# A change to a kernel

A Trainium2 kernel in Tile for eight cores. Each change is traced through the code before it is run; then its result is given, and at the end why.

## The inputs

From the reference program:

~~~python
kernel_name = 'mk_adaln_d1_jaxref_r8_4c51af'
~~~

The reference program's inputs, by name, type and shape, before any split over the cores:

~~~text
L0_attn_x: bfloat16 [1, 2048, 256]
L0_attn_in_proj_w: bfloat16 [1160, 256]
L0_attn_conv_w: bfloat16 [640, 4]
L0_attn_conv_b: bfloat16 [640]
L0_attn_dt_bias: bfloat16 [8]
L0_attn_A_log: bfloat16 [8]
L0_attn_D: bfloat16 [8]
L0_attn_norm_w: bfloat16 [512]
L0_attn_out_proj_w: bfloat16 [256, 512]
L0_ffn_router_w: bfloat16 [256, 64]
L0_ffn_router_bias: bfloat16 [64]
L0_ffn_wg: bfloat16 [64, 256, 64]
L0_ffn_wu: bfloat16 [64, 256, 64]
L0_ffn_wd: bfloat16 [64, 64, 256]
L0_ffn_swg: bfloat16 [2, 256, 256]
L0_ffn_swu: bfloat16 [2, 256, 256]
L0_ffn_swd: bfloat16 [2, 256, 256]
L0_c: bfloat16 [1, 256]
L0_wmod: bfloat16 [256, 1536]
~~~

## The kernel

This version passes the check below.

~~~python
import contextlib
import numpy as np
import ml_dtypes
import concourse.bass as bass
from concourse import mybir
from concourse.libnrt import PhysicalAddress
from concourse.replica_groups import get_dma_mask_from_physical, logical_to_physical_core_id
BF = mybir.dt.bfloat16
F32 = mybir.dt.float32
ACT = mybir.ActivationFunctionType
ALU = mybir.AluOpType
NC8 = 8
ALL = [list(range(NC8))]
def input_shard_spec():
    return {}
def _tables():
    i = np.arange(128)
    ident = np.eye(128, dtype=np.float32)
    U = (i[:, None] > i[None, :]).astype(np.float32)
    V = (i[:, None] <= i[None, :]).astype(np.float32)
    one = np.ones((128, 128), np.float32)
    dup = ident[:, 64:128]
    nhi = i % 16
    dm = (np.arange(16)[None, :] == nhi[:, None]).astype(np.float32)
    cb = np.concatenate([ident, dup, U, V, one, V, dm], axis=1).astype(ml_dtypes.bfloat16)
    core = np.zeros((NC8, 128, 130), np.float32)
    jj = i // 16
    for r in range(NC8):
        core[r, :, 0] = float(r > 0)
        core[r, :, 1] = (jj < r)
        for k in range(NC8):
            core[r, k, 2:130] = ((jj < k) & (k < r))
    return cb, core
def kernel(tc, ins, outs):
    nc = tc.nc
    cb_np, core_np = _tables()
    cb_d = nc.inline_tensor(cb_np, name="k_cb")
    core_d = nc.inline_tensor(core_np, name="k_core")
    out = outs[0]
    x_d = ins["L0_attn_x"]
    pools = []
    def mkpool(**kw):
        p = tc.tile_pool(**kw)
        pools.append(p)
        return p.__enter__()
    cst = mkpool(name="cst", bufs=1)
    wk = mkpool(name="wk", bufs=1)
    act_pool = mkpool(name="actp", bufs=14)
    sg_pool = mkpool(name="sgp", bufs=3)
    ps = mkpool(name="ps", bufs=6, space=bass.MemoryType.PSUM)
    pa = mkpool(name="pa", bufs=1, space=bass.MemoryType.PSUM)
    dr = mkpool(name="dr", bufs=1, space=bass.MemoryType.DRAM)
    def psum(shape, dt=F32):
        return ps.tile(shape, dt, tag="b", name="psb")
    V = nc.vector
    S = nc.scalar
    G = nc.gpsimd
    T = nc.tensor
    def mm(o, l, r, start, stop):
        return T.matmul(o, l, r, start=start, stop=stop)
    SY = nc.sync
    BID = mybir.EngineType
    stack = contextlib.ExitStack()
    stack.enter_context(tc.manual_schedule(engines={BID.PE, BID.DVE, BID.Activation, BID.SP, BID.Pool}))
    S.preload_act_table_set("natural_log_exp_and_others")
    cT = cst.tile([128, 2], BF, name="cT")
    S.dma_start(cT[:], ins["L0_c"][0, :].rearrange("(k p) -> p k", p=128))
    cw = cst.tile([128, 5, 4], BF, name="cw")
    S.dma_start(cw[:], ins["L0_attn_conv_w"][:, :].rearrange("(t p) k -> p t k", p=128))
    cbA = cst.tile([128, 192], BF, name="cbA")
    S.dma_start(cbA[:], cb_d[:, 0:192])
    ident = cbA[:, 0:128]
    identx = cbA[:, 0:192]
    wmod = cst.tile([128, 2, 1536], BF, name="wmod")
    wm_v = ins["L0_wmod"][:, :].rearrange("(k p) m -> p k m", p=128)
    win = cst.tile([128, 9, 256], BF, name="win")
    ipw = ins["L0_attn_in_proj_w"]
    pid = SY.partition_id()
    xt = wk.tile([128, 2, 256], BF, name="xt")
    SY.dma_start(xt[:], x_d[0, bass.ds(pid * 256, 256), :].rearrange("(t p) d -> p t d", p=128))
    xh = wk.tile([4, 256], BF, name="xh")
    SY.dma_start(xh[:], x_d[0, bass.ds((pid * 256 + 2044) % 2048, 4), :])
    SY.dma_start(win[:, 4:9, :], ipw[512:1152, :].rearrange("(t p) d -> p t d", p=128))
    wdtr = cst.tile([8, 256], BF, name="wdtr")
    SY.dma_start(wdtr[:], ipw[1152:1160, :])
    cbB = cst.tile([128, 528], BF, name="cbB")
    SY.dma_start(win[:, 0:4, :], ipw[0:512, :].rearrange("(t p) d -> p t d", p=128))
    SY.dma_start(cbB[:], cb_d[:, 192:720])
    Ub = cbB[:, 0:128]
    Vb = cbB[:, 128:256]
    dm = cbB[:, 512:528]
    onesb = cbB[:, 256:384]
    core = cst.tile([128, 130], F32, name="core")
    SY.dma_start(core[:], core_d[bass.ds(pid, 1), :, :].rearrange("a p c -> p (a c)"))
    flag = core[:, 0:1]
    valid = core[:, 1:2]
    sel = core[0:8, 2:130]
    SY.dma_start(wmod[:, :, 512:1536], wm_v[:, :, 512:1536])
    wor = cst.tile([128, 2, 512], BF, name="wor")
    SY.dma_start(wor[:], ins["L0_attn_out_proj_w"][:, :].rearrange("(t p) e -> p t e", p=128))
    rw = cst.tile([128, 2, 64], BF, name="rw")
    SY.dma_start(rw[:], ins["L0_ffn_router_w"][:, :].rearrange("(p k) e -> p k e", k=2))
    swg = cst.tile([128, 2, 2, 256], BF, name="swg")
    SY.dma_start(swg[:], ins["L0_ffn_swg"][:, :, :].rearrange("s (p k) h -> p s k h", k=2))
    swu = cst.tile([128, 2, 2, 256], BF, name="swu")
    SY.dma_start(swu[:], ins["L0_ffn_swu"][:, :, :].rearrange("s (p k) h -> p s k h", k=2))
    hv = cst.tile([128, 3, 8], BF, name="hv")
    G.dma_start(hv[:, 1, :], ins["L0_attn_A_log"][:].partition_broadcast(128))
    cbr = cst.tile([1, 640], BF, name="cbr")
    G.dma_start(cbr[:], ins["L0_attn_conv_b"][:].unsqueeze(0))
    G.dma_start(hv[:, 0, :], ins["L0_attn_dt_bias"][:].partition_broadcast(128))
    G.dma_start(wmod[:, :, 0:512], wm_v[:, :, 0:512])
    NCH = 8
    EC = 64 // NCH
    wgs, wus, wds = [], [], []
    for c in range(NCH):
        wgs.append(cst.tile([128, EC, 2, 64], BF, name=f"wg{c}"))
        wus.append(cst.tile([128, EC, 2, 64], BF, name=f"wu{c}"))
        wds.append(cst.tile([128, EC // 2, 256], BF, name=f"wd{c}"))
    def load_gu0(c):
        es = slice(c * EC, (c + 1) * EC)
        return [SY.dma_start(wgs[c][:], ins["L0_ffn_wg"][es, :, :].rearrange("e (p k) f -> p e k f", k=2))]
    def load_gu1(c):
        es = slice(c * EC, (c + 1) * EC)
        return [SY.dma_start(wus[c][:], ins["L0_ffn_wu"][es, :, :].rearrange("e (p k) f -> p e k f", k=2))]
    def load_gu(c):
        return load_gu0(c) + load_gu1(c)
    def load_d(c):
        es = slice(c * EC, (c + 1) * EC)
        return [SY.dma_start(wds[c][:], ins["L0_ffn_wd"][es, :, :].rearrange("(i a) f d -> (a f) i d", a=2))]
    acc = [pa.tile([128, 512], F32, name=f"acc{t}") for t in range(2)]
    warm = cst.tile([128, 512], BF, name="warm")
    V.memset(warm[:], 0.0)
    onesr_t = cst.tile([1, 128], BF, name="onesr_t")
    V.memset(onesr_t[:], 1.0)
    onesr = onesr_t[:]
    epsb = cst.tile([128, 2], F32, name="epsb")
    V.memset(epsb[:, 0:1], 1e-5)
    V.memset(epsb[:, 1:2], 1e-6)
    lw = wk.tile([128, 8, 112], BF, name="lw")
    V.memset(lw[:], 0.0)
    lw1 = wk.tile([128, 8, 112], BF, name="lw1")
    V.memset(lw1[:], 0.0)
    def dummy(n, cols=512):
        for _ in range(n):
            mm(acc[1][:, 0:cols], warm[:, 0:128], warm[:, 0:cols], True, True)
    def gated(d, name):
        tc.add_manual_dep(d.ins, name, mybir.DependencyInfo(mybir.DependencyClass.Sync, mybir.DependencyReason.DATA), reason="order")
    recvA = wk.tile([8, 8], F32, name="recvA")
    colA = tc.collective(replica_groups=ALL, shared_outs=[recvA[:]], sems=1)
    ccA = colA.__enter__()
    dummy(9)
    csl = cst.tile([128, 4, 2], F32, name="csl")
    S.activation(csl[:, 0, :], cT[:], ACT.Exp, scale=-1.0)
    V.tensor_scalar_add(csl[:, 1, :], csl[:, 0, :], 1.0)
    V.reciprocal(csl[:, 2, :], csl[:, 1, :])
    cs = cst.tile([128, 2], BF, name="cs")
    V.tensor_mul(cs[:], csl[:, 2, :], cT[:])
    csb = cst.tile([128, 2, 128], BF, name="csb")
    md = cst.tile([128, 12], F32, name="md")
    mdp = cst.tile([128, 4], F32, name="mdp")
    def modmm(m, mps):
        sec = m // 2
        for k in range(2):
            if sec in (3, 4):
                l = wmod[:, k, sec * 256 + (m % 2):(sec + 1) * 256:2]
            else:
                l = wmod[:, k, m * 128:(m + 1) * 128]
            mm(mps[:, m:m + 1], l, cs[:, k:k + 1], k == 0, k == 1)
    dg = cst.tile([128, 4, 4, 128], BF, name="dg")
    dgx = cst.tile([128, 4, 192], BF, name="dgx")
    cwf = cst.tile([128, 5, 4], F32, name="cwf")
    def mkdg(eng, ft, k):
        o, i = (dg[:, ft, k, :], ident) if ft < 4 else (dgx[:, k, :], identx)
        if eng is S:
            S.mul(o, i, cwf[:, ft, k:k + 1])
        else:
            eng.tensor_scalar_mul(o, i, cwf[:, ft, k:k + 1])
    V.tensor_copy(cwf[:], cw[:])
    for k in range(4):
        mkdg(V, 0, k)
    for k in range(4):
        mkdg(S, 1, k)
    for ft in (2, 3):
        for k in range(4):
            mkdg(G, ft, k)
    G.dma_start(hv[:, 2, :], ins["L0_attn_D"][:].partition_broadcast(128))
    nwT = cst.tile([128, 4], BF, name="nwT")
    G.dma_start(nwT[:], ins["L0_attn_norm_w"][:].rearrange("(t p) -> p t", p=128))
    rb = cst.tile([128, 64], BF, name="rb")
    G.dma_start(rb[:], ins["L0_ffn_router_bias"][:].partition_broadcast(128))
    G.tensor_copy(csb[:], cs[:].unsqueeze(2).to_broadcast([128, 2, 128]))
    An = cst.tile([128, 8], F32, name="An")
    S.activation(An[:], hv[:, 1, :], ACT.Exp)
    z = wk.tile([128, 2, 256], BF, name="z")
    zh = wk.tile([4, 256], BF, name="zh")
    st1 = wk.tile([128, 3, 6], F32, name="st1")
    ag1 = wk.tile([128, 3, 4], F32, name="ag1")
    winT = cst.tile([128, 2, 1160], BF, name="winT")
    wtp = [psum([128, 640], BF) for _ in range(2)]
    dummy(1)
    for kd in (1, 0):
        p = wtp[kd]
        for j, t in enumerate(range(4, 9)):
            T.transpose(p[:, j * 128:(j + 1) * 128], win[:, t, kd * 128:(kd + 1) * 128], ident)
    dummy(1)
    wdp = psum([128, 2, 8], BF)
    for kd in range(2):
        T.transpose(wdp[:, kd, :], wdtr[:, kd * 128:(kd + 1) * 128], ident[0:8, 0:8])
    V.bn_stats(st1[:, 0, :], xt[:, 0, :])
    V.bn_stats(st1[:, 1, :], xt[:, 1, :])
    V.bn_aggr(ag1[:, 0, 0:2], st1[:, 0, :])
    V.bn_aggr(ag1[:, 1, 0:2], st1[:, 1, :])
    V.bn_stats(st1[0:4, 2, :], xh[:])
    V.bn_aggr(ag1[0:4, 2, 0:2], st1[0:4, 2, :])
    S.activation(ag1[:, 0:2, 2], ag1[:, 0:2, 1], ACT.Ln, bias=epsb[:, 0:1])
    S.activation(ag1[:, 0:2, 3], ag1[:, 0:2, 2], ACT.Exp, scale=-0.5)
    S.activation(ag1[0:4, 2, 2:3], ag1[0:4, 2, 1:2], ACT.Ln, bias=epsb[0:4, 0:1])
    S.activation(ag1[0:4, 2, 3:4], ag1[0:4, 2, 2:3], ACT.Exp, scale=-0.5)
    V.tensor_copy(winT[:, 1, 512:1152], wtp[1][:])
    for t in range(2):
        V.tensor_scalar(z[:, t, :], xt[:, t, :], ag1[:, t, 0:1], ag1[:, t, 3:4], ALU.subtract, ALU.mult)
    V.tensor_scalar(zh[:], xh[:], ag1[0:4, 2, 0:1], ag1[0:4, 2, 3:4], ALU.subtract, ALU.mult)
    S.copy(winT[:, 0, 512:1152], wtp[0][:])
    hT = wk.tile([128, 2, 260], BF, name="hT")
    mps = psum([128, 12])
    for m in range(4):
        modmm(m, mps)
    dummy(1)
    hp_ = [psum([128, 260], BF) for _ in range(2)]
    for t in range(2):
        for kd in range(2):
            T.transpose(hp_[kd][:, 4 + t * 128:4 + (t + 1) * 128], z[:, t, kd * 128:(kd + 1) * 128], ident)
    for kd in range(2):
        T.transpose(hp_[kd][:, 0:4], zh[:, kd * 128:(kd + 1) * 128], ident[0:4, 0:4])
    gate_p = []
    def gateT(kd):
        p = psum([128, 512], BF)
        for t in range(4):
            T.transpose(p[:, t * 128:(t + 1) * 128], win[:, t, kd * 128:(kd + 1) * 128], ident)
        gate_p.append(p)
    for t in range(2):
        mm(acc[t][:], onesr, cbr[:, 0:512], True, False)
        gateT(t)
    V.tensor_scalar_add(mdp[:, 0:2], mps[:, 2:4], 1.0)
    V.tensor_copy(md[:, 0:4], mps[:, 0:4])
    V.tensor_copy(winT[:, :, 1152:1160], wdp[:])
    V.tensor_scalar(hT[:, 0, 0:260], hp_[0][:, 0:260], mdp[:, 0:1], md[:, 0:1], ALU.mult, ALU.add)
    S.activation(hT[:, 1, 0:260], hp_[1][:, 0:260], ACT.Identity, bias=md[:, 1:2], scale=mdp[:, 1:2])
    dps = psum([128, 2, 8])
    for t in range(2):
        for kd in range(2):
            mm(dps[:, t, :], hT[:, kd, 4 + t * 128:4 + (t + 1) * 128], winT[:, kd, 1152:1160], kd == 0, False)
        mm(dps[:, t, :], onesr, hv[0:1, 0, :], False, True)
    ub = wk.tile([128, 5, 260], BF, name="ub")
    up = {}
    def umm(ft):
        p = psum([128, 260])
        for kd in range(2):
            mm(p[:, 0:259], winT[:, kd, 512 + ft * 128:512 + (ft + 1) * 128], hT[:, kd, 1:260], kd == 0, kd == 1)
        up[ft] = p
    def uev(ft, eng):
        (S.copy if eng is S else V.tensor_copy)(ub[:, ft, 0:259], up[ft][:, 0:259])
    for ft in range(5):
        umm(ft)
    dtw = wk.tile([128, 6, 2, 8], F32, name="dtw")
    aH = wk.tile([128, 2, 8], BF, name="aH")
    S.activation(dtw[:, 1], dps[:], ACT.Abs)
    S.activation(dtw[:, 2], dtw[:, 1], ACT.Exp, scale=-1.0)
    S.activation(dtw[:, 3], dtw[:, 2], ACT.Ln, bias=1.0)
    for k in range(4):
        mkdg(V, 4, k)
    V.tensor_copy(winT[:, 0, 0:512], gate_p[0][:])
    V.tensor_copy(winT[:, 1, 0:512], gate_p[1][:])
    V.scalar_tensor_tensor(dtw[:, 4], dps[:], 0.0, dtw[:, 3], ALU.max, ALU.add)
    V.scalar_tensor_tensor(aH[:, 1::-1, :], dtw[:, 4], -1.0, An[:].unsqueeze(1).to_broadcast([128, 2, 8]), ALU.mult, ALU.mult)
    dt = dtw[:, 4]
    abf = aH[:, 1::-1, :]
    uev(0, S)
    uev(1, S)
    uev(2, S)
    uev(3, V)
    uev(4, V)
    def convx(t, fts):
        for ft in fts:
            for k in range(4):
                mm(acc[t][:, ft * 128:(ft + 1) * 128], ub[:, ft, t * 128 + k:t * 128 + k + 128], dg[:, ft, k, :], False, k == 3 and ft == 3)
    xs = wk.tile([128, 2, 512], BF, name="xs")
    xd = wk.tile([128, 2, 512], BF, name="xd")
    Bs = wk.tile([128, 2, 64], BF, name="Bs")
    eps_ = psum([128, 42])
    aHf = aH[:].rearrange("p a h -> p (a h)")
    mm(eps_[:, 0:16], Ub, aHf[:, 0:16], True, False)
    mm(eps_[:, 16:24], Ub, aHf[:, 8:16], False, False)
    mm(eps_[:, 8:16], onesb, aHf[:, 0:8], False, False)
    mm(eps_[:, 32:40], onesb, aHf[:, 0:8], False, False)
    mm(eps_[:, 24:32], onesb, aHf[:, 8:16], False, False)
    mm(eps_[:, 32:40], onesb, aHf[:, 8:16], False, False)
    for hh in range(2):
        mm(eps_[hh * 64:(hh + 1) * 64, 40:41], cbr[0:1, 576:640], onesr[:, 0:1], False, True)
    wE = wk.tile([128, 4, 8], F32, name="wE")
    wgt = wk.tile([128, 3, 8], F32, name="wgt")
    atot = wk.tile([1, 8], F32, name="atot")
    S.activation(wE[:], eps_[:, 0:32].rearrange("p (a h) -> p a h", a=4), ACT.Exp)
    S.copy(atot[:], eps_[0:1, 32:40])
    S.preload_act_table_set("silu_and_others")
    (sA,) = ccA.sems
    iA = ccA.remote_dma_broadcast_einops(recvA[:], atot[:], remote_sem=sA, repeat="R p c -> S (R p) c")
    ccA.wait_inc(sA, iA, acquire=[recvA[:]])
    colA.__exit__(None, None, None)
    V.tensor_scalar_mul(ub[:, :, 0:3], ub[:, :, 0:3], flag)
    wgi = V.tensor_mul(wgt[:, 1::-1, :], wE[:, 0:2], dt[:, ::-1, :])
    aU = wk.tile([128, 2, 8, 128], BF, name="aU")
    def mkaU(E, t):
        E.tensor_mul(aU[:, t], Ub.unsqueeze(1).to_broadcast([128, 8, 128]), abf[:, t, :].unsqueeze(2).to_broadcast([128, 8, 128]))
    mkaU(G, 0)
    convx(1, (0, 1, 2, 3))
    pB = psum([128, 2, 64])
    for t in range(2):
        for k in range(4):
            mm(pB[:, t, :], ub[:, 4, t * 128 + k:t * 128 + k + 128], dgx[:, k, 0:64], k == 0, False)
        mm(pB[:, t, :], onesr, cbr[:, 512:576], False, True)
    convx(0, (0, 1, 2, 3))
    def silux(t, hf):
        c = slice(hf * 256, hf * 256 + 256)
        S.activation(xs[:, t, c], acc[t][:, c], ACT.Silu)
    def mkxd(t, hf):
        c = slice(hf * 256, hf * 256 + 256)
        V.tensor_mul(xd[:, t, c].rearrange("p (h q) -> p h q", h=4), xs[:, t, c].rearrange("p (h q) -> p h q", h=4),
                     wgt[:, t, hf * 4:hf * 4 + 4].unsqueeze(2).to_broadcast([128, 4, 64]))
    cbC = cst.tile([128, 1], F32, name="cbC")
    V.tensor_copy(cbC[:], eps_[:, 40:41])
    V.tensor_mul(wgt[:, 2, :], wE[:, 2, :], dt[:, 0, :])
    dmv = cst.tile([128, 16], BF, name="dmv")
    V.tensor_scalar_mul(dmv[:], dm, valid)
    mkaU(V, 1)
    silux(1, 0)
    silux(1, 1)
    mkxd(1, 0)
    mkxd(1, 1)
    pC = psum([128, 256])
    for k in range(4):
        mm(pC[:], dgx[:, k, 64:192], ub[:, 4, k:k + 256], k == 0, k == 3)
    sg = wk.tile([128, 4, 256], BF, name="sg")
    sg_p = []
    for i2 in range(2):
        p = psum([128, 2, 256])
        for i in range(2):
            ft = i2 * 2 + i
            for kd in range(2):
                mm(p[:, i, :], winT[:, kd, ft * 128:(ft + 1) * 128], hT[:, kd, 4:260], kd == 0, kd == 1)
        sg_p.append(p)
    S.activation(Bs[:], pB[:], ACT.Silu)
    silux(0, 0)
    silux(0, 1)
    mkxd(0, 0)
    mkxd(0, 1)
    CT = wk.tile([128, 256], BF, name="CT")
    BT = wk.tile([64, 256], BF, name="BT")
    S.activation(CT[:], pC[:], ACT.Silu, bias=cbC[:, 0:1])
    for i2 in range(2):
        S.activation(sg[:, i2 * 2:i2 * 2 + 2, :], sg_p[i2][:], ACT.Silu)
    S.preload_act_table_set("natural_log_exp_and_others")
    sp = [psum([64, 256]) for _ in range(2)]
    for hf in range(2):
        c = slice(hf * 256, hf * 256 + 256)
        for t in (1, 0):
            mm(sp[hf][:], Bs[:, t, :], xd[:, t, c], t == 1, t == 0)
    mps2 = psum([128, 12])
    for m in range(4, 10):
        modmm(m, mps2)
    xdt = wk.tile([128, 2, 512], BF, name="xdt")
    xD = wk.tile([128, 2, 512], BF, name="xD")
    def mkx(o, t, w):
        G.tensor_mul(o[:, t, :].rearrange("p (h q) -> p h q", h=8), xs[:, t, :].rearrange("p (h q) -> p h q", h=8),
                     w.unsqueeze(2).to_broadcast([128, 8, 64]))
    mkx(xdt, 1, dt[:, 1, :])
    mkx(xD, 1, hv[:, 2, :])
    recvS = wk.tile([128, 4, 512], BF, name="recvS")
    colS = tc.collective(replica_groups=ALL, shared_outs=[recvS[:]], sems=1)
    ccS = colS.__enter__()
    mkx(xdt, 0, dt[:, 0, :])
    pBT = psum([64, 256], BF)
    for t in range(2):
        T.transpose(pBT[:, t * 128:(t + 1) * 128], Bs[:, t, :], ident)
    st_sb = wk.tile([64, 512], BF, name="st_sb")
    for hf in range(2):
        ev = V.tensor_copy(st_sb[:, hf * 256:hf * 256 + 256], sp[hf][:])
    (sS,) = ccS.sems
    iS = ccS.remote_dma_broadcast_einops(recvS[:], st_sb[:], remote_sem=sS, repeat="R (b a) c -> S (R a) b c", sizes={"a": 16})
    ccS.wait_inc(sS, iS, acquire=[recvS[:]])
    colS.__exit__(None, None, None)
    swd = cst.tile([128, 4, 256], BF, name="swd")
    stream = []
    def push(ds, after=None):
        for d in ds:
            if len(stream) >= 3:
                gated(d, stream[-3].ins.name)
            if after is not None:
                gated(d, after.ins.name)
                after = None
            stream.append(d)
    push(load_gu(0), wgi)
    push([SY.dma_start(swd[:], ins["L0_ffn_swd"][:, :, :].rearrange("s (q p) d -> p (s q) d", p=128))])
    push(load_d(0))
    push(load_gu(1), ev)
    for c in range(2, NCH - 1):
        push(load_gu(c))
        if c > 2:
            push(load_d(c - 2))
    V.tensor_copy(md[:, 4:10], mps2[:, 4:10])
    V.tensor_copy(BT[:], pBT[:])
    V.tensor_scalar_add(mdp[:, 2:4], md[:, 8:10], 1.0)
    ga = cst.tile([128, 3, 2], F32, name="ga")
    g_ = md[:, 4:6]
    V.tensor_scalar(ga[:, 0, :], g_, 0.0, 0.5, ALU.is_ge, ALU.subtract)
    V.scalar_tensor_tensor(ga[:, 1, :], g_, -1.0, g_, ALU.mult, ALU.max)
    V.tensor_scalar(ga[:, 1, :], ga[:, 1, :], 0.25, 2.0, ALU.max, ALU.mult)
    mkx(xD, 0, hv[:, 2, :])
    xdp = wk.tile([128, 1, 512], BF, name="xdp")
    mkx(xdp, 0, wgt[:, 2, :])
    wps = psum([128, 8])
    mm(wps[:], sel, recvA[:], True, True)
    wx = wk.tile([128, 8], F32, name="wx")
    S.activation(wx[:], wps[:], ACT.Exp)
    L0 = wk.tile([128, 8, 128], BF, name="L0")
    L1 = wk.tile([128, 8, 128], BF, name="L1")
    M0 = wk.tile([128, 8, 128], BF, name="M0")
    M1 = wk.tile([128, 8, 128], BF, name="M1")
    sdo = wk.tile([128, 4, 256], BF, name="sdo")
    Cp = wk.tile([128, 4, 256], BF, name="Cp")
    for i2 in range(2):
        p = psum([128, 2, 256])
        for j in range(2):
            h = (i2 * 2 + j) * 2
            for t in range(2):
                for hh in range(2):
                    mm(p[hh * 64:(hh + 1) * 64, j, t * 128:(t + 1) * 128], abf[:, t, h + hh:h + hh + 1].to_broadcast([128, 64]), Vb, True, True)
        S.activation(sdo[:, i2 * 2:i2 * 2 + 2, :], p[:], ACT.Exp)
    nwf = cst.tile([128, 4], F32, name="nwf")
    G.tensor_copy(nwf[:], nwT[:])
    gp = psum([128, 2, 128])
    for t in range(2):
        for a in range(2):
            mm(gp[a * 64:(a + 1) * 64, t, :], BT[:, t * 128 + a * 64:t * 128 + (a + 1) * 64], CT[0:64, t * 128:(t + 1) * 128], True, True)
    Gm = wk.tile([128, 2, 128], BF, name="Gm")
    V.tensor_mul(ga[:, 2, :], ga[:, 0, :], ga[:, 1, :])
    V.tensor_mul(Gm[:], gp[:], Vb.unsqueeze(1).to_broadcast([128, 2, 128]))
    dga = cst.tile([128, 2, 128], BF, name="dga")
    for kh in range(2):
        V.tensor_scalar_mul(dga[:, kh, :], ident, ga[:, 2, kh:kh + 1])
    wx1 = wk.tile([128, 8], F32, name="wx1")
    V.tensor_mul(wx1[:], wx[:], wE[:, 3, :])
    V.tensor_mul(lw[:, :, 48:64], dmv[:].unsqueeze(1).to_broadcast([128, 8, 16]), wx[:].unsqueeze(2).to_broadcast([128, 8, 16]))
    V.tensor_mul(lw1[:, :, 48:64], dmv[:].unsqueeze(1).to_broadcast([128, 8, 16]), wx1[:].unsqueeze(2).to_broadcast([128, 8, 16]))
    for t in range(2):
        ts_ = slice(t * 128, (t + 1) * 128)
        G.tensor_mul(Cp[:, :, ts_], sdo[:, :, ts_], CT[:, ts_].unsqueeze(1).to_broadcast([128, 4, 128]))
    def mkM(t, hq):
        c = slice(hq * 4, hq * 4 + 4)
        V.tensor_mul((M0, M1)[t][:, c], (L0, L1)[t][:, c], Gm[:, t, :].unsqueeze(1).to_broadcast([128, 4, 128]))
    for t in range(2):
        for hq in range(2):
            p = psum([128, 4, 128])
            for j in range(4):
                for a in range(2):
                    mm(p[a * 64:(a + 1) * 64, j, :], aU[:, t, hq * 4 + j, a * 64:(a + 1) * 64], Vb, True, True)
            S.activation((L0, L1)[t][:, hq * 4:hq * 4 + 4, :], p[:], ACT.Exp)
            mkM(t, hq)
    gath = wk.tile([128, 2, 8, 256], BF, name="gath")
    for r in range(8):
        G.memset(gath[:, :, r, :], 0.0)
    yps = [psum([128, 4, 128]) for _ in range(2)]
    sin_p = psum([128, 4, 64])
    sin = wk.tile([128, 4, 64], BF, name="sin")
    yf = wk.tile([128, 2, 4, 128], BF, name="yf")
    ysq = wk.tile([128, 2, 4, 128], BF, name="ysq")
    woT = cst.tile([128, 4, 256], BF, name="woT")
    for t in range(2):
        for i in range(4):
            for a in range(2):
                mm(yps[t][a * 64:(a + 1) * 64, i, :], xD[:, t, i * 128 + a * 64:i * 128 + (a + 1) * 64], ident, i == 0, False)
    wop = []
    for e2 in range(2):
        p = acc[e2][:].rearrange("p (j c) -> p j c", j=2)
        for j in range(2):
            for kh in range(2):
                for a in range(2):
                    mm(p[a * 64:(a + 1) * 64, j, kh * 128:(kh + 1) * 128], wor[:, kh, (e2 * 2 + j) * 128 + a * 64:(e2 * 2 + j) * 128 + (a + 1) * 64], dga[:, kh, :], j == 0 and kh == 0, j == 1 and kh == 1)
        wop.append(p)
    def wev(e2, j):
        S.mul(woT[:, e2 * 2 + j, :], wop[e2][:, j, :], nwf[:, e2 * 2 + j:e2 * 2 + j + 1])
    wev(0, 0)
    wev(0, 1)
    wev(1, 0)
    def states(o, w, first):
        for i in range(4):
            for b in range(4):
                for hh in range(2):
                    h = 2 * i + hh
                    mm(o[hh * 64:hh * 64 + 64, i, :], w[:, h, 48 - b * 16:112 - b * 16], recvS[:, b, h * 64:(h + 1) * 64], first and b == 0, b == 3 and (first or i == 3))
    states(sin_p, lw, True)
    V.tensor_copy(sin[:], sin_p[:])
    sin1_p = psum([128, 4, 64])
    sin1 = wk.tile([128, 4, 64], BF, name="sin1")
    def ydiag(t, s_, m_):
        for i in range(4):
            for hh in range(2):
                h = i * 2 + hh
                mm(yps[t][hh * 64:(hh + 1) * 64, i, :], xdt[:, s_, h * 64:(h + 1) * 64], m_(h), False, False)
    def yoff(t):
        for i in range(4):
            for hh in range(2):
                q = slice(hh * 64, (hh + 1) * 64)
                mm(yps[t][q, i, :], (sin[q, i, :], sin1[q, i, :])[t], Cp[q, i, t * 128:(t + 1) * 128], False, i == 3)
    z2 = wk.tile([128, 2, 256], BF, name="z2")
    rr = wk.tile([128, 2, 2], F32, name="rr")
    onec = onesb[:, 0:1]
    h2T = wk.tile([128, 2, 256], BF, name="h2T")
    st2 = wk.tile([128, 2, 6], F32, name="st2")
    ag2 = wk.tile([128, 2, 4], F32, name="ag2")
    x1 = wk.tile([128, 2, 256], F32, name="x1")
    gb = cst.tile([128, 4, 256], F32, name="gb")
    def vsum(t):
        for i in range(4):
            for a in range(2):
                q = slice(a * 64, (a + 1) * 64)
                mm(acc[t][q, 320:321], ysq[:, t, i, q], onec, i == 0, i == 3)
    def oproj(t, r=range(4)):
        for i in r:
            for a in range(2):
                q = slice(a * 64, (a + 1) * 64)
                mm(op[t][q, :], yf[:, t, i, q], woT[:, i, :], i == 0, i == 3)
    def rstd(t):
        S.activation(rr[:, 0, t:t + 1], acc[t][:, 320:321], ACT.Ln, bias=epsb[:, 1:2], scale=1.0 / 512)
        S.activation(rr[:, 1, t:t + 1], rr[:, 0, t:t + 1], ACT.Exp, scale=-0.5)
    def res(t):
        V.scalar_tensor_tensor(x1[:, t, :], op[t][:], rr[:, 1, t:t + 1], xt[:, t, :], ALU.mult, ALU.add)
        V.bn_stats(st2[:, t, :], x1[:, t, :])
        V.bn_aggr(ag2[:, t, 0:2], st2[:, t, :])
    def rstd2(t):
        S.activation(ag2[:, t, 2:3], ag2[:, t, 1:2], ACT.Ln, bias=epsb[:, 0:1])
        S.activation(ag2[:, t, 3:4], ag2[:, t, 2:3], ACT.Exp, scale=-0.5)
    def mkz(t):
        V.tensor_scalar(z2[:, t, :], x1[:, t, :], ag2[:, t, 0:1], ag2[:, t, 3:4], ALU.subtract, ALU.mult)
    def trz(t):
        for k in range(2):
            if t == 0:
                T.transpose(h2p[t][k], z2[:, t, k::2], ident)
            else:
                for a in range(2):
                    mm(h2p[t][k][a * 64:(a + 1) * 64], z2[:, t, k + 128 * a:128 * (a + 1):2], ident, True, True)
    def evz(t):
        c = slice(t * 128, (t + 1) * 128)
        V.tensor_scalar(h2T[:, 0, c], h2p[t][0], mdp[:, 2:3], md[:, 6:7], ALU.mult, ALU.add)
        if t == 0:
            V.bn_aggr(ag2[:, 1, 0:2], st2[:, 1, :])
        S.activation(h2T[:, 1, c], h2p[t][1], ACT.Identity, bias=md[:, 7:8], scale=mdp[:, 3:4])
    def logits(t):
        for k in range(2):
            for a in range(2):
                q = slice(a * 64, (a + 1) * 64)
                mm(lps[t][q, :], h2T[:, k, t * 128 + a * 64:t * 128 + (a + 1) * 64], rw[:, k, :], k == 0, k == 1)
    def expl(t):
        V.reduce_max(sm[t][:, 9:10], lps[t], axis=mybir.AxisListType.X, negate=True)
        S.activation(lb[t][:, 1, :], lps[t], ACT.Exp, bias=sm[t][:, 9:10])
        V.tensor_add(lb[t][:, 0, :], lps[t], rb[:])
    def idle(n):
        for _ in range(n):
            mm(acc[1][:, 0:256], warm[:, 0:128], warm[:, 0:256], True, True)
    ydiag(0, 0, lambda h: M0[:, h, :])
    for hh in range(2):
        mm(sin1_p[hh * 64:(hh + 1) * 64, :, :], Bs[:, 0, :], xdp[:, 0, :].rearrange("p (i a q) -> p a i q", i=4, a=2)[:, hh], True, False)
    states(sin1_p, lw1, False)
    S.copy(sin1[:], sin1_p[:])
    wev(1, 1)
    yoff(0)
    ydiag(1, 1, lambda h: M1[:, h, :])
    V.tensor_mul(yf[:, 0], yps[0][:], sg[:, :, 0:128])
    V.tensor_mul(ysq[:, 0], yf[:, 0], yf[:, 0])
    yoff(1)
    op = [psum([128, 256]) for _ in range(2)]
    oproj(0, range(3))
    vsum(0)
    oproj(0, range(3, 4))
    V.tensor_mul(yf[:, 1], yps[1][:], sg[:, :, 128:256])
    rstd(0)
    S.activation(ysq[:, 1], yf[:, 1], ACT.Square)
    oproj(1)
    vsum(1)
    rstd(1)
    h2a = [psum([128, 128], BF) for _ in range(2)]
    lps = [psum([128, 64])[:], acc[1][:, 256:320]]
    h2p = [[h2a[0][:], h2a[1][:]], [acc[0][:, 384:512], acc[1][:, 384:512]]]
    lb = [wk.tile([128, 4, 64], F32, name=f"lb{t}") for t in range(2)]
    sm = [wk.tile([128, 16], F32, name=f"sm{t}") for t in range(2)]
    cm = [wk.tile([128, 64], BF, name=f"cm{t}") for t in range(2)]
    for k in range(2):
        mm(acc[0][:, 0:256], csb[:, k, :], wmod[:, k, 1280:1536], k == 0, k == 1)
    res(0)
    V.scalar_tensor_tensor(x1[:, 1, :], op[1][:], rr[:, 1, 1:2], xt[:, 1, :], ALU.mult, ALU.add)
    rstd2(0)
    S.activation(gb[:, 1, :], acc[0][:, 0:256], ACT.Abs)
    S.copy(gb[:, 3, :], acc[0][:, 0:256])
    G.tensor_scalar(gb[:, 0, :], gb[:, 3, :], 0.0, 0.5, ALU.is_ge, ALU.subtract)
    G.tensor_scalar(gb[:, 1, :], gb[:, 1, :], 0.25, 2.0, ALU.max, ALU.mult)
    gbh = cst.tile([128, 256], BF, name="gbh")
    G.tensor_mul(gbh[:], gb[:, 0, :], gb[:, 1, :])
    def pre(E, w, sl=slice(0, 4)):
        n = sl.stop - sl.start
        E.tensor_mul(w[:, sl], w[:, sl], gbh[:].unsqueeze(1).to_broadcast([128, n, 256]))
    pre(G, swd)
    mkz(0)
    V.bn_stats(st2[:, 1, :], x1[:, 1, :])
    idle(7)
    trz(0)
    idle(1)
    evz(0)
    rstd2(1)
    mkz(1)
    logits(0)
    combT = wk.tile([64, 256], BF, name="combT")
    comb_d = dr.tile([64, 256], BF, name="comb_d")
    cbts = [wk.tile([128, 8, 256], BF, name=f"cbt{c}") for c in range(4)]
    NG = 18
    LAG = 10
    acts = {}
    pgu = {}
    def gu_mm(g, ts=(0, 256), parts=(0, 1)):
        if g not in pgu:
            if g == 3:
                pgu[g] = tuple(acc[t][:].rearrange("p (m c) -> p m c", m=2) for t in range(2))
            else:
                pgu[g] = (psum([128, 2, 256]), psum([128, 2, 256]))
        pg, pu = pgu[g]
        c_ = slice(*ts)
        for (pp, sw, ws) in [((pg, swg, wgs), (pu, swu, wus))[i] for i in parts]:
            for m in range(2):
                for k in range(2):
                    for a in range(2):
                        if g < 2:
                            l = sw[:, g, k, m * 128 + a * 64:m * 128 + (a + 1) * 64]
                        else:
                            c, r = divmod((g - 2) * 2 + m, EC // 2)
                            l = ws[c][:, 2 * r + a, k, :]
                        mm(pp[a * 64:(a + 1) * 64, m, c_], l, h2T[:, k, c_], k == 0, k == 1)
    def gu_ew(g):
        pg, pu = pgu.pop(g)
        sgt = sg_pool.tile([128, 2, 256], BF, name="sgt")
        S.activation(sgt[:], pg[:], ACT.Silu)
        at = act_pool.tile([128, 2, 256], BF, name="at")
        V.tensor_mul(at[:], sgt[:], pu[:])
        acts[g] = at
    def scale(g):
        if g >= 2:
            at = acts[g]
            a2 = act_pool.tile([128, 2, 256], BF, name="a2", tag="a2", bufs=14)
            c, r = divmod((g - 2) * 2, 8)
            V.tensor_mul(a2[:], at[:], cbts[c][:, r:r + 2, :])
            acts[g] = a2
    def down(g, ts):
        at = acts[g]
        for t in ts:
            for m in range(2):
                if g < 2:
                    r = swd[:, g * 2 + m, :]
                else:
                    i = (g - 2) * 2 + m
                    c, q = divmod(i, EC // 2)
                    r = wds[c][:, q, :]
                for a in range(2):
                    mm(acc[t][a * 64:(a + 1) * 64, 0:256], at[:, m, t * 128 + a * 64:t * 128 + (a + 1) * 64], r, g == 0 and m == 0, g == NG - 1 and m == 1)
    expl(0)
    gu_mm(0, (0, 128))
    gu_mm(1, (0, 128), (0,))
    trz(1)
    evz(1)
    gu_mm(1, (0, 128), (1,))
    gu_mm(2, (0, 128), (0,))
    logits(1)
    gu_mm(2, (0, 128), (1,))
    for g in range(3):
        gu_mm(g, (128, 256))
    expl(1)
    S.preload_act_table_set("silu_and_others")
    def top(t):
        V.max(sm[t][:, 0:8], lb[t][:, 0, :])
    def combine(t):
        V.scalar_tensor_tensor(lb[t][:, 2, :], lb[t][:, 0, :], sm[t][:, 3:4], lb[t][:, 1, :], ALU.is_ge, ALU.mult, accum_out=sm[t][:, 10:11])
        V.reciprocal(sm[t][:, 11:12], sm[t][:, 10:11])
        V.tensor_scalar_mul(cm[t][:], lb[t][:, 2, :], sm[t][:, 11:12])
    for t in range(2):
        top(t)
    for t in range(2):
        combine(t)
    gu_mm(3)
    gu_ew(0)
    gu_ew(1)
    cps = psum([64, 256], BF)
    for t in range(2):
        T.transpose(cps[:, t * 128:(t + 1) * 128], cm[t][:], ident)
    V.tensor_copy(combT[:], cps[:])
    G.dma_start(comb_d[:], combT[:])
    cv = comb_d[:, :].rearrange("(i a) t -> a i t", a=2)
    gu_ew(2)
    gu_ew(3)
    for c in range(4):
        for a in range(2):
            cb_i = G.dma_start(cbts[c][a * 64:(a + 1) * 64, :, :], cv[a, c * 8:(c + 1) * 8, :].unsqueeze(0).to_broadcast([64, 8, 256]))
        if c == 0:
            push(load_gu(NCH - 1), cb_i)
            for c_ in range(NCH - 3, NCH):
                push(load_d(c_))
        if c == 2:
            pre(G, wds[3])
    for c in range(4, 6):
        pre(G, wds[c])
    for b in range(2, NG // 2):
        g0 = 2 * b
        gu_mm(g0)
        gu_mm(g0 + 1)
        dn = [g for g in (g0 - LAG, g0 - LAG + 1) if g >= 0]
        if b >= 6:
            for g in {6: (2, 3, 4, 5), 7: (6, 7, 8, 9), 8: (12, 13)}[b]:
                scale(g)
        gu_ew(g0)
        gu_ew(g0 + 1)
        if b < 5:
            pre(V, wds[b - 2])
        if b == 7:
            scale(10)
            scale(11)
        for g in dn:
            down(g, (0, 1))
    rest = range(NG - LAG, NG)
    for c in (6, 7):
        for a in range(2):
            scale(2 * c + 2 + a)
            pre(V, wds[c], slice(2 * a, 2 * a + 2))
    o2 = [wk.tile([128, 256], BF, name=f"o2_{t}") for t in range(2)]
    ov = out[0, :, :].rearrange("(r t p) d -> p t r d", r=8, p=128)
    def fin(t):
        V.tensor_add(o2[t][:], acc[t][:, 0:256], x1[:, t, :])
    for g in rest[:-2]:
        down(g, (0,))
    for g in rest[:2]:
        down(g, (1,))
    for g in rest[-2:]:
        down(g, (0,))
    fin(0)
    for g in rest[2:]:
        down(g, (1,))
    fin(1)
    with tc.collective(replica_groups=ALL, shared_outs=[gath[:]], sems=2) as c2:
        for t in range(2):
            s2 = c2.sems[t]
            for arm in tc.SwitchCoreId([mybir.EngineType.Pool], n=128):
                r = arm.logical % 8
                base = arm.logical - r
                if r == 0:
                    tot = 0
                    for q in range(1, 8):
                        sp_ = logical_to_physical_core_id(base + q, 0)
                        tot += bin(get_dma_mask_from_physical(sp_, arm.pa.phys)).count("1")
                    if t == 0:
                        c2.wait_entry_barrier(synchronizes=[gath[:]])
                    c2.wait_inc(s2, tot, acquire=[gath[:, t]])
                else:
                    dphys = logical_to_physical_core_id(base, 0)
                    dpa = PhysicalAddress.from_phys(dphys)
                    mask = get_dma_mask_from_physical(arm.pa.phys, dphys)
                    c2.remote_dma(gath[:, t, r, :], o2[t][:], remote_sem=s2,
                                  pid=dpa.pnc, routing_id=dpa.rid, dma_engine_mask=mask)
    for t in range(2):
        nc.sync.dma_start(ov[:, t, 0], o2[t][:])
        nc.sync.dma_start(ov[:, t, 1:8], gath[:, t, 1:8])
    stack.close()
    for p in reversed(pools):
        p.__exit__(None, None, None)
~~~

## The check

Each version is built for the chip and then run in the instruction-level simulator with its race detector on. The run must end, and the outputs must be finite and agree with the reference within bounds. A version can fail by a data race, a semaphore race, a deadlock, NaN or inf, wrong values, a read of memory that it has not written, or a refusal by the build. The simulator fills memory that was never written with NaN and refuses most reads of bytes that still belong to an earlier tile. Tile gives a tile its slot at its first write; tiles of one tag take their slots in the order in which the code first writes them, while other ready work may be reordered; a deadlock over slots is found when the kernel is built. The race detector takes semaphore waits and drains, with what follows from them, as order. Queue order serves between TensorE's matmuls and transposes, except in the row-tile case below; on another engine it does not order a compute instruction's write after an earlier compute instruction's read, whatever the distance. It also counts as data races, when nothing orders them, two engines on one PSUM bank and 32-partition quadrant, reads included; two matmuls from different row tiles of one tiling mode into one bank and quadrant; and two Pool instructions in which different Q7 cores both read or both write the same 16 partitions, the cores being counted from each operand's start partition. A wait on an engine's compute instruction covers its earlier compute instructions. Most reads of SBUF or PSUM bytes last written under another tensor's name are refused, padding included.

## Change 1, to the kernel above

~~~diff
--- before.py
+++ after.py
@@ -226,7 +226,7 @@
     mps = psum([128, 12])
     for m in range(4):
         modmm(m, mps)
-    dummy(1)
+    mm(acc[1][:], onesr, cbr[:, 0:512], True, False)
     hp_ = [psum([128, 260], BF) for _ in range(2)]
     for t in range(2):
         for kd in range(2):
@@ -239,8 +239,8 @@
         for t in range(4):
             T.transpose(p[:, t * 128:(t + 1) * 128], win[:, t, kd * 128:(kd + 1) * 128], ident)
         gate_p.append(p)
-    for t in range(2):
-        mm(acc[t][:], onesr, cbr[:, 0:512], True, False)
+    mm(acc[0][:], onesr, cbr[:, 0:512], True, False)
+    for t in range(2):
         gateT(t)
     V.tensor_scalar_add(mdp[:, 0:2], mps[:, 2:4], 1.0)
     V.tensor_copy(md[:, 0:4], mps[:, 0:4])
@@ -564,7 +564,6 @@
     def expl(t):
         V.reduce_max(sm[t][:, 9:10], lps[t], axis=mybir.AxisListType.X, negate=True)
         S.activation(lb[t][:, 1, :], lps[t], ACT.Exp, bias=sm[t][:, 9:10])
-        V.tensor_add(lb[t][:, 0, :], lps[t], rb[:])
     def idle(n):
         for _ in range(n):
             mm(acc[1][:, 0:256], warm[:, 0:128], warm[:, 0:256], True, True)
@@ -675,13 +674,15 @@
     gu_mm(1, (0, 128), (0,))
     trz(1)
     evz(1)
+    V.tensor_add(lb[0][:, 0, :], lps[0], rb[:])
     gu_mm(1, (0, 128), (1,))
     gu_mm(2, (0, 128), (0,))
+    gu_mm(2, (0, 128), (1,))
     logits(1)
-    gu_mm(2, (0, 128), (1,))
     for g in range(3):
         gu_mm(g, (128, 256))
     expl(1)
+    V.tensor_add(lb[1][:, 0, :], lps[1], rb[:])
     S.preload_act_table_set("silu_and_others")
     def top(t):
         V.max(sm[t][:, 0:8], lb[t][:, 0, :])
~~~

### Trace

1. Hunks in order.
 - Hunk 1: `dummy(1)` after the first `modmm` calls becomes `mm(acc[1][:], onesr, cbr[:, 0:512], True, False)`. It touches the `acc[1]` bank.
 - Hunk 2: the bias matmul stays for `acc[0]` only, then two `gateT` calls follow. It touches `acc[0]` and tag "b".
 - Hunk 3: `expl` loses `V.tensor_add(lb[t][:, 0, :], lps[t], rb[:])`.
 - Hunk 4: that add returns for t=0 after `evz(1)` and for t=1 after `expl(1)`. `logits(1)` moves behind `gu_mm(2, (0, 128), (1,))`. It touches `lps[0]` (tag "b"), `lps[1]` = `acc[1][:, 256:320]`, and the `pu` of group 2.

2. Hunk 1 operands: `onesr` comes from `V.memset(onesr_t[:], 1.0)`, and `cbr` from the second G DMA, `G.dma_start(cbr[:], ...)`. Both are traced long before. The output is 512 fp32, one full bank, with K=1 on both operands. That DMA waits on nothing in PE, so an earlier PE wait on it closes no cycle. Legal.

3. Is the early bias in `acc[1]` wiped before `convx(1)` adds to it? `dummy` writes `acc[1]` with start True. Its calls are `dummy(9)`, one before the `win` transposes, one after them, and the one now replaced; none follows. `idle` comes only after the scan. The other bias matmul goes to `acc[0]`, and the rest of the PE work in between (`hp_`, `gate_p`, `dps`, `umm`, `eps_`) goes to tag "b" tiles. The Trainium skill's PSUM page says a `first_mm` clears only its own bank's bits, so other banks leave these set. `convx(1, (0, 1, 2, 3))` uses start False and adds onto the bias over all 512 columns. The suspicion ends there.

4. Row tiles: the K=1 matmul follows K=128 dummies into the same bank, and K=128 convolutions follow it. They do not have different row positions within one tiling mode: K=1 starts at partition 0, and the K=128 ones span the whole array. TensorE queue order holds between them.

5. Hunk 2: `acc[0]` still gets its start before `convx(0)`. First writes on tag "b" remain `mps`, `hp_[0]`, `hp_[1]`, gate 0, gate 1, so no tile changes place in the sequence.

6. Hunk 4, slots: does the later add on `lps[0]` starve a first write? The tag has six slots. Counting from `yps[0]`=0: `yps[1]`=1, `sin_p`=2, `sin1_p`=3, `op`=4,5, `h2a`=6,7, `lps[0]`=8, group 0 =9,10, group 1 `pg`=11, group 1 `pu`=12, group 2 `pg`=13, group 2 `pu`=14, `cps`=15. Live tiles up to 13 can be `lps[0]`, both of group 0, both of group 1 and `pg` of group 2: six. Tile 14 therefore needs `lps[0]` released.

7. Does that release depend on PE work behind tile 14? The first write of 14 is `gu_mm(2, (0, 128), (1,))`. The V queue before the add holds `mkz(1)`, `V.reduce_max` for t=0, and `V.tensor_scalar(h2T[:, 0, c], h2p[t][0], ...)` of `evz(1)`. That last one needs `trz(1)`, which on PE precedes `gu_mm(1, (0, 128), (1,))` and hence tile 14. `trz(1)` itself writes `acc[0]` and `acc[1]` columns 384:512 and takes no slot. Before it only tiles 9, 10 and 11 are written, on slots freed by `yps[1]` and `op`, whose readers (`V.tensor_mul(yf[:, 1], ...)`, `res(0)`, the second `x1` instruction) are earlier. Tiles 12 and 13 take `h2a`, freed by `evz(0)`. The add is traced ahead of tile 14's write, so the wait is satisfiable.

8. Could `logits(1)` be needed by anything before its new place? Its readers are `expl(1)` and the second add, both later. It reads `h2T` columns 128:256, produced by `evz(1)`. `gu_mm(2, (0, 128), (1,))` reads columns 0:128 and writes its own bank, so the swap exchanges independent work.

9. Bank overlap in `acc[1]`: `logits(1)` writes 256:320 while ScalarE's `evz(1)` reads 384:512 of that bank. `logits(1)` with k=1 needs `h2T[:, 1, c]`, but k=0 needs only the V half, so data alone would not order it. The same tensor is involved, and Tile serializes a same-bank pair of two engines within a tensor; that puts the write after the read. Its start clears bits, not data.

10. The t=0 add: `lps[0]` is the only PSUM input and `rb` is in SBUF, a legal pairing. ScalarE's Exp reads the same `lps[0]` bank; the same tracker orders the two readers. `lb[0][:, 0, :]` is written before `top(0)`, which is after both adds.

11. The t=1 add follows `expl(1)` directly, as it did inside the function. `gu_mm(3)` overwrites `acc[1]` only after it, with a traced write-after-read dependency.

12. Weighing: values are unchanged, every wait has a producer ahead of it. The riskiest access is the first write of group 2's `pu` into the slot that `lps[0]` holds longer; it closes on the add needing nothing beyond `trz(1)`. The forecast is a pass.

Verdict before the run: it passes the check (chance of passing: 94 in 100).

### Result

The version passed the check.

## Why change 1 passed

A near version deadlocked:

~~~text
concourse.bass_interp.DeadlockException: Deadlock detected!
Tile psb_917 (needed by I-926, InstMatmult from kernel.py::60) is waiting for a slot of tag 'b' of pool 'ps' (bufs=6); all of that tag's slots are held by psb_822, psb_874, psb_875, psb_892, psb_893, psb_916.
If the tiles on a line above must be live at the same time, raise bufs= for their tag or give some of them another tag.
Core 0, ins I-927, InstMatmult from kernel.py::60 deadlocked waiting for instruction I-926, InstMatmult from kernel.py::60 to start in instruction I-927
Core 0, ins I-928, InstMatmult from kernel.py::60 deadlocked waiting for instruction I-926, InstMatmult from kernel.py::60 to start in instruction I-928
~~~

From that version to this one:

~~~diff
--- before.py
+++ after.py
@@ -675,4 +675,5 @@
     trz(1)
     evz(1)
+    V.tensor_add(lb[0][:, 0, :], lps[0], rb[:])
     gu_mm(1, (0, 128), (1,))
     gu_mm(2, (0, 128), (0,))
@@ -682,7 +683,7 @@
         gu_mm(g, (128, 256))
     expl(1)
+    V.tensor_add(lb[1][:, 0, :], lps[1], rb[:])
     S.preload_act_table_set("silu_and_others")
     def top(t):
-        V.tensor_add(lb[t][:, 0, :], lps[t], rb[:])
         V.max(sm[t][:, 0:8], lb[t][:, 0, :])
     def combine(t):
~~~

The place most likely to break is the first write of `pu` of group 2, by `gu_mm(2, (0, 128), (1,))`. By then the six slots of tag `b` are held by `lps[0]`, both tiles of groups 0 and 1, and `pg` of group 2. `pu` needs the slot of `lps[0]`, so that tile's last reader must not depend on PE work queued behind this write.

`V.tensor_add(lb[0][:, 0, :], lps[0], rb[:])`, placed right after `evz(1)`, keeps this right. On VectorE it waits for `evz(1)` and so for `trz(1)`, which PE issues ahead of `pu`.

In the near version the add stood in `top(t)`, behind the `V.reduce_max` of `expl(1)`. That reads `lps[1]`, written by `logits(1)`, which PE issues after `gu_mm(2, (0, 128), (1,))`. The cycle is `pu`, add, `expl(1)`, `logits(1)`, `pu`. The message fits: psb_917 (likely `pu`) waits for a slot while six tiles are held, psb_822 likely being `lps[0]`. That build gave no program.

In the earlier kernel the add sat inside `expl(0)`, and `logits(1)` came before `pu`. The deciding rule is from the message and the check: a first write waits for a free slot, and a cycle through that wait is refused. A chip run: not run.

The trace in hindsight. Steps 6 and 7 decided it: they counted the six live tiles, found that tile 14 needs the slot of `lps[0]`, and showed that the add depends on nothing beyond `trz(1)`. The near version's message lists the same number of holders, six. The simulator pass settles the slot doubt of step 7 and, for the simulator, the early bias of step 3 and the same-bank order of steps 9 and 10. Step 9 rests on the tracker's stated behaviour, not on a printed wait. Step 8 calls the swap independent as to data; the slot dependence that makes the swap matter is carried by steps 6 and 7.

To carry over. When a read of a PSUM tile is moved later, or a matmul is moved behind the first write of another tile of the same tag, count the live tiles at that first write and check that the last reader of the tile to be freed waits for nothing that the engine issues after it.
